# A change to a kernel

A Trainium2 kernel in raw Bass. Each change is traced through the code before it is run; then its result is given, and at the end why.

## The inputs

From the reference program:

~~~python
kernel_name = 'mk_decoder_postln_d1_seqx_r8_951b7f'
~~~

The reference program's inputs, by name, type and shape:

~~~text
x: float32 [32, 64, 256]
ctx_512: float32 [32, 64, 64]
L0_attn_Wq: float32 [256, 256]
L0_attn_Wk: float32 [256, 256]
L0_attn_Wv: float32 [256, 256]
L0_attn_Wg: float32 [256, 256]
L0_attn_Wp: float32 [256, 256]
L0_xattn_Wq: float32 [2048, 256]
L0_xattn_w_kc_q: float32 [16, 128, 192]
L0_xattn_w_kc_kv: float32 [16, 128, 64]
L0_xattn_W_qr: float32 [16, 192, 64]
L0_xattn_W_kr: float32 [16, 64, 64]
L0_xattn_Wo: float32 [256, 2048]
L0_ffn_gate_weight: float32 [32, 256]
L0_ffn_gate_up_proj: float32 [32, 192, 256]
L0_ffn_down_proj: float32 [32, 256, 96]
L0_ffn_layer_alpha: float32 []
~~~

## The kernel

This version passes the check below. Parts that the changes do not touch are left out, as marked.

~~~python
from contextlib import ExitStack
import numpy as np
import concourse.bass as bass
from concourse import mybir
F32 = mybir.dt.float32
F32R = mybir.dt.float32r
I32 = mybir.dt.int32
ALU = mybir.AluOpType
ACT = mybir.ActivationFunctionType
AX = mybir.AxisListType.X
P = 128
D = 256
KC = D // P
SEQ = 64
TOKENS = 32 * SEQ
TILES = 4
BT = TILES * P
BLOCKS = TOKENS // BT
SEQS = BT // SEQ
PAIRS = 8
DC = 64
DQ = 192
HALF = DQ // 2
EXPERTS = 32
INTER = 96
TOPK = 8
TAU = 0.05
GROUP = 4
ROWS = GROUP * INTER // P
SHARE = INTER // ROWS
GROUPS = EXPERTS // GROUP
GW = GROUP * INTER
LN_EPS = 1e-5
RMS_EPS = float(np.finfo(np.float32).eps)
RSQRT_SEED = 1597463007.0
def build(nc, a, out, c_dram):
    ctx = ExitStack()
    sb = lambda stack, name, shape, dt=F32: stack.enter_context(nc.sbuf_tensor(name, shape, dt))
    sem = lambda name: ctx.enter_context(nc.semaphore(name))
# ... lines 40 to 53 left out
    xn = sb(att, "xn", [P, TILES, D])
# ... lines 55 to 66 left out
    x1 = sb(att, "x1", [P, TILES, D])
# ... lines 68 to 73 left out
    rt = sb(att, "rt", [P, 4, TILES, EXPERTS])
# ... lines 75 to 117 left out
    GU = KC * 2 * GW
    def gate_up(w, kc, gu, j):
        o = (kc * 2 + gu) * GW + j * P
        return w[:, o:o + P]
    def down(w, j, m):
        o = GU + j * D + m * P
        return w[:, o:o + P]
    ps = ctx.enter_context(nc.psum_tensor("ps", [P, 8, 512], F32))
    bank = lambda i: ps[:, i, :]
    LOGITS = ps[:, 7, KC * P:KC * P + TILES * EXPERTS]
    LAST_LOGITS = ps[:, 4, 0:TILES * EXPERTS]
# ... lines 129 to 138 left out
    s_xn = sem("xn_ready")
    s_xt = sem("xT_in_psum")
# ... lines 141 to 148 left out
    s_x1c = sem("x1_copied")
# ... lines 150 to 152 left out
    s_qr, s_lq = sem("latent_q_in_psum"), sem("latent_q_ready")
    s_sc, s_sub, s_exp, s_nrm = sem("xscores_in_psum"), sem("shifted_ready"), sem("exp_ready"), sem("weights_ready")
    s_tp, s_at = sem("weightsT_in_psum"), sem("weightsT_ready")
    s_av, s_ct = sem("latent_ctx_in_psum"), sem("latent_ctx_ready")
    s_uo, s_r2, s_x2 = sem("xattn_out_in_psum"), sem("xattn_residual_ready"), sem("x2_ready")
    s_x2t, s_x2T = sem("x2T_in_psum"), sem("x2T_ready")
    s_lg = sem("logits_in_psum")
    s_lsub, s_lexp, s_c = sem("logits_shifted"), sem("logits_exp_ready"), sem("routing_ready")
# ... lines 161 to 173 left out
    class Own:
        def __init__(self, eng, s):
            self.eng, self.s, self.n = eng, s, 0
        def step(self, ins):
            ins.then_inc(self.s, 1)
            self.n += 1
            return self.n
        def need(self, n=None):
            self.eng.wait_ge(self.s, self.n if n is None else n)
        def restart(self):
            self.need()
            self.eng.sem_clear(self.s)
            self.n = 0
    def split_matmuls(pe, dst, l_hi, l_lo, r_hi, r_lo, first, last, check=False):
        pe.matmul(dst, l_hi, r_hi, start=first, stop=False, skip_group_check=check)
        pe.matmul(dst, l_hi, r_lo, start=False, stop=False, skip_group_check=check)
        return pe.matmul(dst, l_lo, r_hi, start=False, stop=last, skip_group_check=check)
    def rsqrt(dve, own, value, y, t):
        own.need()
        own.step(dve.tensor_scalar(y.bitcast(I32), value.bitcast(I32), -0.5, RSQRT_SEED, ALU.mult, ALU.add))
        for _ in range(4):
            own.need()
            own.step(dve.tensor_tensor(t, y, y, ALU.mult))
            own.need()
            own.step(dve.scalar_tensor_tensor(out=t, in0=t, scalar=-0.5, in1=value, op0=ALU.mult, op1=ALU.mult))
            own.need()
            own.step(dve.scalar_tensor_tensor(out=y, in0=t, scalar=1.5, in1=y, op0=ALU.add, op1=ALU.mult))
    STEPS = 2 * BLOCKS * ROWS
    NB = 2 * BLOCKS
    def place(k):
        return k // (BLOCKS * ROWS) % 2, k // ROWS % BLOCKS, k % ROWS
    cols = lambda n: slice(n * BT, (n + 1) * BT)
    def over_groups(eng, body):
        body(0, True, False)
        with eng.Fori(0, GROUPS // 2 - 2) as i:
            body(i + 1, False, False)
        body(GROUPS // 2 - 1, False, True)
    C_BANKS = (6, 7, 5, 4)
    def turn_c(pe, n):
        if n == LAST:
            pe.wait_ge(s_c, BLOCKS)
        else:
            pe.wait_ge(s_kept, 32 * LAST + 1)
        for t in range(TILES):
            src = rt[:, 3, t, :] if n == LAST else c_all[:, TILES * n + t, :]
            mm = pe.transpose(ps[0:EXPERTS, C_BANKS[n], t * P:(t + 1) * P], src, ident[:])
        mm.then_inc(s_ctp, 1)
    def cT_out(act, n):
        act.wait_ge(s_q, 24 * BLOCKS)
        act.wait_ge(s_ctp, n + 1)
        act.activation(cT[0:EXPERTS, cols(n)], ps[0:EXPERTS, C_BANKS[n], :], ACT.Copy).then_inc(s_cT, 1)
    def y_hi_out(act, n):
        src = x2T[:] if n == LAST else x2T_all[:, :, cols(n)]
        if n == LAST:
            act.wait_ge(s_x2T, 4 * BLOCKS)
        else:
            act.wait_ge(s_q, 24 * BLOCKS)
            act.wait_ge(s_kept, 32 * LAST + 1)
        act.activation(y_hi[:, :, cols(n)], src, ACT.Copy).then_inc(s_yhi, 1)
    def y_lo_out(pool, n):
        src = x2T[:] if n == LAST else x2T_all[:, :, cols(n)]
        pool.wait_ge(s_yhi, n + 1)
        pool.tensor_tensor(y_lo[:, :, cols(n)], src, y_hi[:, :, cols(n)].bitcast(F32), ALU.subtract).then_inc(s_ylo, 1)
    def f_hi_out(act, w, part):
        s = slice(part * 768, (part + 1) * 768)
        act.activation(f_hi[:, w, s], f_raw[:, w, s], ACT.Copy).then_inc(s_fhi, 1)
    def f_lo_out(pool, w, g):
        pool.wait_ge(s_fhi, g * 3 + 3)
        pool.tensor_tensor(f_lo[:, w], f_raw[:, w], f_hi[:, w].bitcast(F32), ALU.subtract).then_inc(s_flo, 1)
    TURN_C = 7
    X2_STEP, LOGITS_STEP, ROUTE_STEP = 0, 1, 2
    def ffn_scalar(act, x2T_out):
        def body(it, first, last):
            base = it * STEPS
            def hi(k):
                act.wait_ge(s_hc, base + k + 1)
                if not first or k >= 3:
                    act.wait_ge(s_d, base + k - 2)
                act.activation(h_hi[:, k % 3], hc[:, k % 2], ACT.Copy).then_inc(s_hhi, 1)
            for k in range(STEPS):
                act.wait_ge(s_g, base + k + 1)
                if not first or k >= 2:
                    act.wait_ge(s_su, base + k - 1)
                act.activation(sg[:, k % 2], bank(2 * (k % 2)), ACT.Silu).then_inc(s_sg, 1)
                if not first or k >= 1:
                    hi(k - 1)
                if first and k == X2_STEP:
                    x2T_out(LAST, 3, 7)
                if first and k == LOGITS_STEP:
                    act.wait_ge(s_lsub, BLOCKS)
                    act.activation(rt[:, 1], rt[:, 0], ACT.Exp).then_inc(s_lexp, 1)
                if first and k == 3:
                    y_hi_out(act, LAST)
                if first and k == TURN_C:
                    cT_out(act, LAST)
                if 4 <= k < 7:
                    if k == 4:
                        act.wait_ge(s_fload[1], it * 32 + 32)
                    f_hi_out(act, 1, k - 4)
                if 14 <= k < 17 and not last:
                    if k == 14:
                        act.wait_ge(s_fload[0], it * 32 + 64)
                        act.wait_ge(s_d, base + STEPS // 2)
                    f_hi_out(act, 0, k - 14)
            if last:
                hi(STEPS - 1)
        over_groups(act, body)
    def ffn_pool(pool):
        y_lo_out(pool, LAST)
        def body(it, first, last):
            f_lo_out(pool, 1, 2 * it + 1)
            if not last:
                f_lo_out(pool, 0, 2 * it + 2)
        over_groups(pool, body)
    def ffn_sync(sp, keep_x2):
        def load(w, g):
            sp.dma_start(f_raw[:, w, 0:GU], a["L0_ffn_gate_up_proj"][g]).then_inc(s_fload[w], 16)
            sp.dma_start(f_raw[:, w, GU:], a["L0_ffn_down_proj"][g]).then_inc(s_fload[w], 16)
        def load_c(w, g, n):
            rows = c_dram[g, :, cols(n)].unsqueeze(1).broadcast_to((GROUP, SHARE, BT))
            sp.dma_start(cb[:, w, cols(n)], rows).then_inc(s_cb[w][n], 16)
        def store_c(n):
            sp.wait_ge(s_cT, n + 1)
            sp.dma_start(c_dram.rearrange("g e t -> (g e) t")[:, cols(n)], cT[0:EXPERTS, cols(n)]).then_inc(s_cdram, 16)
            sp.wait_ge(s_cdram, 16 * n + 16)
            load_c(0, 0, n)
            load_c(1, 1, n)
        sp.wait_ge(s_qr, PAIRS * BLOCKS)
        sp.wait_ge(s_q, 24 * BLOCKS)
        sp.wait_ge(s_kept, 32 * LAST + 1)
        load(0, 0)
# ... lines 305 to 317 left out
        for n in range(BLOCKS):
            sp.wait_ge(s_res, TILES * (n + 1))
            sp.dma_start(out[n], res[:, n]).then_inc(s_out, 16)
        sp.wait_ge(s_out, 16 * BLOCKS)
    FINAL_BANKS = (4, 4, 0, 2)
    FINAL_STEP = 19
    def ffn_vector(dve, own, shift_logits, route):
        dve.sem_inc(s_acc, 1)
        def final_norm(n, part):
# ... lines 327 to 346 left out
            def lo(k):
                dve.wait_ge(s_hhi, base + k + 1)
                if not first or k >= 3:
                    dve.wait_ge(s_d, base + k - 2)
                dve.tensor_tensor(h_lo[:, k % 3], hc[:, k % 2], h_hi[:, k % 3].bitcast(F32), ALU.subtract)\
                    .then_inc(s_hlo, 1)
            def accumulate(nb):
                n = nb % BLOCKS
                if first and nb == LAST:
                    dve.wait_ge(s_kept, 32 * LAST + 17)
                dve.wait_ge(s_d, base + ROWS * (nb + 1))
                dve.wait_ge(s_acc, it * NB + nb + 1)
                dve.tensor_tensor(acc[:, :, cols(n)], acc[:, :, cols(n)], ps[:, 6:8, :], ALU.add).then_inc(s_acc, 1)
# ... lines 360 to 387 left out
    def ffn_tensor(pe, turn_x2, logits):
        def body(it, first, last):
            base = it * STEPS
            def up(k):
# ... lines 392 to 398 left out
                if first and k == 0:
                    pe.wait_ge(s_sub, 4 * BLOCKS)
                if first and k == 1:
                    pe.wait_ge(s_at, 4 * BLOCKS)
                if not first or k >= 2:
                    pe.wait_ge(s_su, base + k - 1)
# ... lines 405 to 409 left out
            def dn(k):
                w, n, j = place(k)
                pe.wait_ge(s_hlo, base + k + 1)
                if first and k == 0:
                    pe.wait_ge(s_r2, 4 * BLOCKS)
                    pe.wait_ge(s_x2T, 4 * BLOCKS)
                if j == 0:
                    pe.wait_ge(s_acc, it * NB + k // ROWS + 1)
                for m in range(KC):
                    mm = split_matmuls(pe, bank(6 + m), down(f_hi[:, w], j, m), down(f_lo[:, w], j, m),
                                       h_hi[:, k % 3], h_lo[:, k % 3], j == 0, j == ROWS - 1)
                mm.then_inc(s_d, 1)
            def turn_out(n):
                pe.wait_ge(s_acc, GROUPS * BLOCKS - BLOCKS + n + 2)
                if n == 1:
                    pe.wait_ge(s_res, TILES)
                if n >= 2:
                    pe.wait_ge(s_su, GROUPS * BLOCKS * ROWS + n - LAST)
                f = FINAL_BANKS[n]
                for t in range(TILES):
                    for m in range(KC):
                        c = n * BT + t * P
                        mm = pe.transpose(ps[:, f + t // 2, (t % 2) * D + m * P:(t % 2) * D + (m + 1) * P],
                                          acc[:, m, c:c + P], ident[:])
                mm.then_inc(s_ft, 1)
            for k in range(STEPS):
                up(k)
                if not first or k >= 2:
                    dn(k - 2)
                if first and k == X2_STEP:
                    pe.wait_ge(s_x2T, 4 * BLOCKS - 1)
                    turn_x2(LAST, 3, 7)
                if first and k == LOGITS_STEP:
                    logits(LAST, LAST_LOGITS)
                if first and k == TURN_C:
                    turn_c(pe, LAST)
                if last and k == FINAL_STEP:
                    turn_out(0)
                if last and k == FINAL_STEP + 3:
                    turn_out(1)
            if last:
# ... lines 451 to 456 left out
    LAST = BLOCKS - 1
    def over_blocks(eng, linear, pairs, cross):
        linear(0)
        pairs(0, False, True)
        with eng.Fori(0, LAST - 1) as b:
            cross(b, True)
            pairs(b + 1, True, True)
        cross(LAST - 1, True)
        pairs(LAST, True, False)
        cross(LAST, False)
    @block.sync
    def _(sp):
        def load_x(b):
            sp.dma_start(xb[:], a["x"][b]).then_inc(s_xb, 16)
        def load_kv(b):
            for h in range(2):
                sp.dma_start(kv[64 * h:64 * h + 64, :, :], a["ctx_512"][b]).then_inc(s_kv, 16)
# ... lines 474 to 498 left out
        def keep_x2(b):
            sp.wait_ge(s_x2T, 4 * b + 4)
            sp.dma_start(x2T_all[:, :, bass.ts(b, BT)], x2T[:]).then_inc(s_kept, 16)
        def keep_c(b):
            sp.wait_ge(s_c, b + 1)
            sp.dma_start(c_all[:, bass.ts(b, TILES), :], rt[:, 3, :, :]).then_inc(s_kept, 16)
        def next_kv(b):
            sp.wait_ge(s_bd, 2 * b + 2)
            load_kv(b + 1)
        def next_x(b):
            sp.wait_ge(s_r1, 2 * b + 2)
            load_x(b + 1)
# ... lines 511 to 521 left out
    def _(pool):
# ... lines 523 to 527 left out
        def rope_kv(b):
            pool.wait_ge(s_kv, 32 * b + 32)
            for lo, src in ((0, 32), (32, 0)):
                sink = ropek[:, 1, lo:lo + 32].unsqueeze(1).broadcast_to((P, SEQS, 32))
                pool.tensor_tensor(kt[:, :, lo:lo + 32], kv[:, :, src:src + 32], sink, ALU.mult).then_inc(s_kprod, 1)
            pool.wait_ge(s_kprod, 3 * b + 2)
            pool.tensor_tensor(kv[:], kv[:], cosk, ALU.mult).then_inc(s_kprod, 1)
        def diagonal(b):
            pool.wait_ge(s_kprod, 3 * b + 3)
            for h in range(2):
                r = slice(64 * h, 64 * h + 64)
                if h:
                    pool.wait_ge(s_bd, 2 * b + 1)
                pool.tensor_tensor(bd[r, :, 64 * h:64 * h + 64], kv[r], kt[r], ALU.add).then_inc(s_bd, 1)
            pool.wait_ge(s_bd, 2 * b + 2)
        def linear(b):
            rope_kv(b)
            diagonal(b)
        def pairs(b, later, following):
            if later:
                pool.wait_ge(s_uo, 4 * b)
            for p in range(PAIRS):
                for k in range(3):
                    pool.wait_ge(s_rp, 24 * b + 3 * p + k + 1)
                    if p >= 2 and k == 0:
                        pool.wait_ge(s_qr, 8 * b + p - 1)
                    pool.tensor_tensor(roped[:, p % 2, k], prod[:, 2 * k], prod[:, 2 * k + 1], ALU.add)\
                        .then_inc(s_rope, 1)
        def cross(b, following):
            if following:
                rope_kv(b + 1)
                pool.wait_ge(s_seqfree, b + 1)
                diagonal(b + 1)
            else:
                for n in range(LAST):
                    y_lo_out(pool, n)
                    if n == 0:
                        f_lo_out(pool, 0, 0)
# ... lines 566 to 568 left out
    def _(act):
        def squares(b):
            act.wait_ge(s_xb, 16 * b + 16)
            for t in range(TILES):
                act.activation(xn[:, t], xb[:, t], ACT.Square, accum_out=ss[:, t:t + 1]).then_inc(s_ss, 1)
        def xT_hi_out(b, m, s_in, s_done):
            act.wait_ge(s_in, 2 * b + m + 1)
            act.activation(xT_hi[:, m], bank((6, 7)[m]), ACT.Copy).then_inc(s_done, 1)
        def tanh(b, i):
            act.wait_ge(s_pj, 8 * b + i + 1)
            act.activation(qkgv[:, (0, 1, 2, 3, 6, 7, 4, 5)[i]], bank(6 + i % 2), ACT.Tanh, scale=0.5).then_inc(s_th, 1)
        def x2T_out(b, t, f):
            act.wait_ge(s_x2t, 4 * b + t + 1)
            if t == 0:
                act.wait_ge(s_kept, 32 * b + 1)
            act.activation(x2T[:, :, t * P:(t + 1) * P],
                           ps[:, f, 0:KC * P].rearrange("p (c s) -> p c s", c=KC), ACT.Copy).then_inc(s_x2T, 1)
        def bdT_out(b, i):
            act.wait_ge(s_bdt, 2 * b + i + 1)
            act.activation(bdT[:, 4 * i:4 * i + 4, :].rearrange("p s n -> p (s n)"), bank(6 + i), ACT.Copy)\
                .then_inc(s_bdT, 1)
        def a_hi_out(k):
            p, kc = k // KC, k % KC
            act.wait_ge(s_aps, k + 1)
            act.activation(a_hi[:, kc, p, :], ps[:, k % 4, 0:384], ACT.Copy).then_inc(s_ahi, 1)
        def linear(b):
            squares(b)
            act.wait_ge(s_raw0, 64)
            for i in range(4):
                act.activation(w_hi[:, i], raw_w[i], ACT.Copy).then_inc(s_whi, 1)
            xT_hi_out(b, 0, s_xt, s_xthi)
            xT_hi_out(b, 1, s_xt, s_xthi)
            tanh(b, 0)
            tanh(b, 1)
            for p in range(PAIRS):
                act.wait_ge(s_mps, p + 1)
                act.activation(m_w[:, p, :], ps[:, 4 + p % 2, 0:384], ACT.Copy).then_inc(s_m, 1)
            for i in range(2, 8):
                tanh(b, i)
            for k in range(12):
                a_hi_out(k)
            for p in range(PAIRS):
                act.wait_ge(s_ups, p + 1)
                act.activation(u_w[:, p, :], ps[:, 4 + p % 2, 0:D], ACT.Copy).then_inc(s_u, 1)
            xT_hi_out(b, 0, s_x1t, s_x1hi)
            xT_hi_out(b, 1, s_x1t, s_x1hi)
            for k in range(12, 16):
                a_hi_out(k)
            bdT_out(b, 0)
            bdT_out(b, 1)
        def pairs(b, later, following):
            act.wait_ge(s_x1, 4 * b + 4)
            if later:
                x2T_out(b - 1, 3, 7)
            act.activation(x1[:], xn[:], ACT.Copy).then_inc(s_x1c, 1)
            if later:
                act.wait_ge(s_lsub, b)
                act.activation(rt[:, 1], rt[:, 0], ACT.Exp).then_inc(s_lexp, 1)
            for p in range(PAIRS):
                act.wait_ge(s_qr, 8 * b + p + 1)
                act.activation(lq[:, p], bank(6 + p % 2), ACT.Copy).then_inc(s_lq, 1)
                if following and p == 1:
                    act.wait_ge(s_x1c, b + 1)
                    squares(b + 1)
        def cross(b, following):
            n = b + 1
            def expo(t):
                act.wait_ge(s_sub, 4 * b + t + 1)
                act.activation(e[:, t % 2], e[:, t % 2], ACT.Exp).then_inc(s_exp, 1)
            def turned(t):
                act.wait_ge(s_tp, 4 * b + t + 1)
                act.activation(at[:, t % 2], ps[:, 2:4, :].rearrange("p k (r s) -> p (k r) s", s=P), ACT.Copy)\
                    .then_inc(s_at, 1)
            def context(t):
                for h in range(2):
                    act.wait_ge(s_av, 8 * b + 2 * t + h + 1)
                    act.activation(ct[:, :, 64 * h:64 * h + 64], bank(4 + h).rearrange("p (r s) -> p r s", s=SEQ),
                                   ACT.Copy).then_inc(s_ct, 1)
            xout = lambda t: x2T_out(b, t, 5 if following else 7)
            if following:
                xT_hi_out(n, 0, s_xt, s_xthi)
                xT_hi_out(n, 1, s_xt, s_xthi)
                expo(0)
                tanh(n, 0)
                expo(1)
                tanh(n, 1)
                turned(0)
                tanh(n, 2)
                context(0)
                tanh(n, 3)
                expo(2)
                tanh(n, 4)
                turned(1)
                tanh(n, 5)
                context(1)
                tanh(n, 6)
                expo(3)
                xout(0)
                tanh(n, 7)
                turned(2)
                context(2)
                xout(1)
                turned(3)
                context(3)
                xT_hi_out(n, 0, s_x1t, s_x1hi)
                xT_hi_out(n, 1, s_x1t, s_x1hi)
                bdT_out(n, 0)
                bdT_out(n, 1)
                xout(2)
            else:
                expo(0)
                expo(1)
                for m in range(LAST):
                    cT_out(act, m)
                turned(0)
                context(0)
                y_hi_out(act, 0)
                expo(2)
                turned(1)
                context(1)
                act.wait_ge(s_fload[0], 32)
                f_hi_out(act, 0, 0)
                expo(3)
                xout(0)
                turned(2)
                f_hi_out(act, 0, 1)
                context(2)
                f_hi_out(act, 0, 2)
                xout(1)
                turned(3)
                y_hi_out(act, 1)
                context(3)
                xout(2)
                y_hi_out(act, 2)
        over_blocks(act, linear, pairs, cross)
        ffn_scalar(act, x2T_out)
    @block.vector
    def _(dve):
        own = Own(dve, s_own_v)
        bc = lambda x, n: x.unsqueeze(2).broadcast_to((P, x.shape[1], n))
        def norm_rows(src, t0, n, s_done):
            for t in range(t0, t0 + n):
# ... lines 711 to 722 left out
        def rms(b):
            dve.wait_ge(s_ss, 4 * b + 4)
            own.need()
            own.step(dve.tensor_scalar(nt[:, 0], ss, 1.0 / D, RMS_EPS, ALU.mult, ALU.add))
            rsqrt(dve, own, nt[:, 0], nt[:, 1], nt[:, 2])
            own.need()
            for t in range(TILES):
                dve.tensor_scalar(xn[:, t], xb[:, t], nt[:, 1, t:t + 1], None, ALU.mult).then_inc(s_xn, 1)
        def xT_lo_out(b, m, s_in, s_done):
            dve.wait_ge(s_in, 2 * b + m + 1)
            dve.tensor_tensor(xT_lo[:, m], bank(6 + m), xT_hi[:, m].bitcast(F32), ALU.subtract).then_inc(s_done, 1)
        def silu(b, i):
            dve.wait_ge(s_th, 8 * b + i + 1)
            dst = qkgv[:, (0, 1, 2, 3, 6, 7)[i]]
            dve.scalar_tensor_tensor(out=dst, in0=dst, scalar=1.0, in1=bank(6 + i % 2), op0=ALU.add, op1=ALU.mult)\
                .then_inc(s_pa, 1)
        def masked(b):
            dve.wait_ge(s_st, b + 1)
            dve.tensor_tensor(st[:].rearrange("p (t n) -> p t n", n=P), bank(6).rearrange("p (t n) -> p t n", n=P),
                              mask[:].unsqueeze(1).broadcast_to((P, TILES, P)), ALU.mult).then_inc(s_sm, 1)
        def gated(b, m):
            dve.wait_ge(s_ot, 2 * b + m + 1)
            dve.scalar_tensor_tensor(out=gT[:, m], in0=gT[:, m], scalar=1.0, in1=bank((7, 6)[m]),
                                     op0=ALU.add, op1=ALU.mult).then_inc(s_og, 1)
        def residual1(b, i):
            dve.wait_ge(s_y, 2 * b + i + 1)
            dve.scalar_tensor_tensor(
                out=xn[:, 2 * i:2 * i + 2], in0=bank(7 - i).rearrange("p (t n) -> p t n", n=D), scalar=1.0 / 16,
                in1=xb[:, 2 * i:2 * i + 2], op0=ALU.mult, op1=ALU.add).then_inc(s_r1, 1)
        def norm1(b):
            dve.wait_ge(s_r1, 2 * b + 2)
            own.need()
            norm_rows(xn, 0, TILES, s_x1)
        def a_lo_out(k):
            p, kc = k // KC, k % KC
            dve.wait_ge(s_ahi, k + 1)
            dve.tensor_tensor(a_lo[:, kc, p, :], ps[:, k % 4, 0:384], a_hi[:, kc, p, :].bitcast(F32), ALU.subtract)\
                .then_inc(s_alo, 1)
# ... lines 761 to 791 left out
        def times(dst, src, table, r=slice(0, P), o=slice(0, P)):
            return dve.tensor_tensor(
                t64(prod[o, dst, :]), t64(ps[r, src, :]),
                ropeq[r, table, :].unsqueeze(1).broadcast_to((r.stop - r.start, SEQS, SEQ)), ALU.mult)
        def pairs(b, later, following):
            own.need()
            for p in range(PAIRS):
                if following and p == 6:
                    rms(b + 1)
                f = 3 * (p % 2)
                for k in range(3):
                    if p >= 1:
                        dve.wait_ge(s_rope, 24 * b + 3 * p - 2 + k)
                    if k < 2:
                        dve.wait_ge(s_q, 24 * b + 3 * p + 2)
                        times(2 * k, f + k, 2 * k)
                        times(2 * k + 1, f + 1 - k, 2 * k + 1).then_inc(s_rp, 1)
                    else:
                        dve.wait_ge(s_q, 24 * b + 3 * p + 3)
                        times(4, f + 2, 4)
                        times(5, f + 2, 5, slice(64, 128), slice(0, 64))
                        times(5, f + 2, 5, slice(0, 64), slice(64, 128)).then_inc(s_rp, 1)
                if later and p == 0:
                    shift_logits(b - 1, LOGITS)
                if later and 1 <= p < 4:
                    route(b - 1, p - 1)
            own.restart()
        heads = lambda ap: ap.rearrange("p (h l) -> p h l", l=SEQ)
        def shift(b, t):
            dve.wait_ge(s_sc, 4 * b + t + 1)
            if t == 0:
                dve.wait_ge(s_rope, 24 * b + 24)
            if t >= 2:
                dve.wait_ge(s_tp, 4 * b + t - 1)
            sc = ps[:, 0:2, :].rearrange("p k (h l) -> p (k h) l", l=SEQ)
            own.need()
            own.step(dve.tensor_reduce(mx[:, t % 2], sc, AX, ALU.max))
            own.need()
            dve.tensor_tensor(heads(e[:, t % 2]), sc, bc(mx[:, t % 2], SEQ), ALU.subtract).then_inc(s_sub, 1)
        def normalise(b, t):
            dve.wait_ge(s_exp, 4 * b + t + 1)
            own.need()
            own.step(dve.tensor_reduce(sm[:, 0], heads(e[:, t % 2]), AX, ALU.add))
            own.need()
            own.step(dve.reciprocal(sm[:, 1], sm[:, 0]))
            own.need()
            dve.tensor_tensor(heads(e[:, t % 2]), heads(e[:, t % 2]), bc(sm[:, 1], SEQ), ALU.mult).then_inc(s_nrm, 1)
        def residual2(b, t, f):
            dve.wait_ge(s_uo, 4 * b + t + 1)
            if t == 0:
                dve.wait_ge(s_x1c, b + 1)
            dve.tensor_tensor(x1[:, t], ps[:, f, 0:D], x1[:, t], ALU.add).then_inc(s_r2, 1)
        def norm2(b, t):
            dve.wait_ge(s_r2, 4 * b + t + 1)
            own.need()
            norm_rows(x1, t, 1, s_x2)
# ... lines 848 to 850 left out
        def tt(o, x, y, op):
            own.need()
            own.step(dve.tensor_tensor(o, x, y, op))
        def red(o, x, op):
            own.need()
            own.step(dve.tensor_reduce(o, x, AX, op))
        def shift_logits(b, place):
            lg = place.rearrange("p (t x) -> p t x", x=EXPERTS)
            dve.wait_ge(s_lg, b + 1)
            red(row(0), lg, ALU.max)
            own.need()
            dve.tensor_tensor(r0, lg, rb(0), ALU.subtract).then_inc(s_lsub, 1)
        def route(b, part):
            if part == 0:
                dve.wait_ge(s_lexp, b + 1)
                red(row(1), r1, ALU.add)
                own.need()
                own.step(dve.reciprocal(row(2), row(1)))
                tt(r0, r1, rb(2), ALU.mult)
                own.need()
                for t in range(TILES):
                    own.step(dve.max(top[:, t, :], r0[:, t]))
                own.need()
                for t in range(TILES):
                    own.step(dve.match_replace(r1[:, t], top[:, t, :], r0[:, t], -1.0))
                own.need()
                own.step(dve.scalar_tensor_tensor(out=r2, in0=r1, scalar=0.0, in1=r0, op0=ALU.is_lt, op1=ALU.mult))
            elif part == 1:
                red(row(0), r2, ALU.add)
                own.step(dve.tensor_tensor(row(3), top[:, :, 7], neg.broadcast_to((P, TILES)), ALU.mult))
                own.step(dve.tensor_scalar(rs[:, 4, 0:1], neg, -1.0, 1.0, ALU.mult, ALU.add))
                own.need()
                own.step(dve.tensor_scalar(row(1), row(0), 1e-12, None, ALU.max))
                own.step(dve.scalar_tensor_tensor(out=row(3), in0=top[:, :, 0], scalar=rs[:, 4, 0:1], in1=row(3),
                                                  op0=ALU.mult, op1=ALU.add))
                own.need()
                own.step(dve.reciprocal(row(2), row(1)))
                own.step(dve.tensor_tensor(r1, r0, rb(3), ALU.is_equal))
                own.need()
                own.step(dve.tensor_tensor(r2, r2, rb(2), ALU.mult))
                own.step(dve.tensor_tensor(r1, r1, rev_index[:].unsqueeze(1).broadcast_to((P, TILES, EXPERTS)),
                                           ALU.mult))
                red(row(5), r1, ALU.max)
                own.step(dve.tensor_scalar(r0, r2, alpha[:, 0:1], None, ALU.mult))
                tt(r1, r1, rb(5), ALU.is_equal)
                tt(r1, r1, r2, ALU.mult)
            else:
                red(row(6), r0, ALU.max)
                own.need()
                own.step(dve.tensor_scalar(row(7), row(6), TAU, None, ALU.is_lt))
                own.step(dve.scalar_tensor_tensor(out=r2, in0=r0, scalar=TAU, in1=r2, op0=ALU.is_ge, op1=ALU.mult))
                tt(r1, r1, rb(7), ALU.mult)
                tt(r2, r2, r1, ALU.add)
                red(row(0), r2, ALU.add)
                own.need()
                own.step(dve.tensor_scalar(row(1), row(0), 1e-12, None, ALU.max))
                own.need()
                own.step(dve.reciprocal(row(2), row(1)))
                own.need()
                dve.wait_ge(s_kept, 32 * b + 1)
                dve.tensor_tensor(r3, r2, rb(2), ALU.mult).then_inc(s_c, 1)
        def cross(b, following):
            n = b + 1
            if following:
                shift(b, 0)
                xT_lo_out(n, 0, s_xthi, s_xtlo)
                xT_lo_out(n, 1, s_xthi, s_xtlo)
                shift(b, 1)
                normalise(b, 0)
                silu(n, 0)
                silu(n, 1)
                normalise(b, 1)
                silu(n, 2)
                silu(n, 3)
                shift(b, 2)
                silu(n, 4)
                residual2(b, 0, 4)
                normalise(b, 2)
                silu(n, 5)
                norm2(b, 0)
                shift(b, 3)
                residual2(b, 1, 4)
                normalise(b, 3)
                masked(n)
                norm2(b, 1)
                gated(n, 0)
                gated(n, 1)
                residual1(n, 0)
                residual1(n, 1)
                residual2(b, 2, 4)
                norm1(n)
                xT_lo_out(n, 0, s_x1hi, s_x1lo)
                xT_lo_out(n, 1, s_x1hi, s_x1lo)
                norm2(b, 2)
                residual2(b, 3, 4)
                norm2(b, 3)
            else:
                shift(b, 0)
                shift(b, 1)
                normalise(b, 0)
                normalise(b, 1)
                shift(b, 2)
                residual2(b, 0, 6)
                normalise(b, 2)
                norm2(b, 0)
                shift(b, 3)
                residual2(b, 1, 6)
                normalise(b, 3)
                norm2(b, 1)
                residual2(b, 2, 6)
                norm2(b, 2)
                residual2(b, 3, 6)
                norm2(b, 3)
# ... lines 964 to 966 left out
    def _(pe):
        def turn_x(b, m, s_in, s_done):
            for t in range(TILES):
                pe.wait_ge(s_in, 4 * b + t + 1)
                mm = pe.transpose(ps[:, 6 + m, t * P:(t + 1) * P], xn[:, t, m * P:(m + 1) * P], ident[:])
            mm.then_inc(s_done, 1)
        def projection(b, i):
            w, m = (0, 1, 2, 3)[i // 2], i % 2
            if i == 0:
                pe.wait_ge(s_xtlo, 2 * b + 2)
            if i >= 2:
                pe.wait_ge(s_pa, 6 * b + i - 1)
            if w == 2:
                for t in (2 * m, 2 * m + 1):
                    s = slice(t * P, (t + 1) * P)
                    for kc in range(KC):
                        mm = split_matmuls(pe, ps[:, 6 + m, (t % 2) * D:(t % 2 + 1) * D], xT_hi[:, kc, s],
                                           xT_lo[:, kc, s], w_hi[:, w, kc, :], w_lo[:, w, kc, :],
                                           kc == 0, kc == KC - 1)
            else:
                s = slice(m * P, (m + 1) * P)
                for kc in range(KC):
                    mm = split_matmuls(pe, bank(6 + m), w_hi[:, w, kc, s], w_lo[:, w, kc, s], xT_hi[:, kc, :],
                                       xT_lo[:, kc, :], kc == 0, kc == KC - 1)
            mm.then_inc(s_pj, 1)
        def self_scores(b):
            pe.wait_ge(s_th, 8 * b + 7)
            for t in range(TILES):
                s = slice(t * P, (t + 1) * P)
                for kc in range(KC):
                    mm = pe.matmul(ps[:, 6, s], kT[:, kc, s], qT[:, kc, s], start=kc == 0, stop=kc == KC - 1)
            mm.then_inc(s_st, 1)
        def self_context(b, m):
            if m == 0:
                pe.wait_ge(s_th, 8 * b + 8)
                pe.wait_ge(s_pa, 6 * b + 6)
                pe.wait_ge(s_sm, b + 1)
            for t in range(TILES):
                s = slice(t * P, (t + 1) * P)
                mm = pe.matmul(ps[:, 7 - m, s], v[:, t, m * P:(m + 1) * P], st[:, s], start=True, stop=True)
            mm.then_inc(s_ot, 1)
        def attn_out(b, i):
            pe.wait_ge(s_og, 2 * b + 2)
            for t in (2 * i, 2 * i + 1):
                for kc in range(KC):
                    mm = pe.matmul(ps[:, 7 - i, (t % 2) * D:(t % 2 + 1) * D], gT[:, kc, t * P:(t + 1) * P],
                                   wp[:, kc, :], start=kc == 0, stop=kc == KC - 1)
            mm.then_inc(s_y, 1)
        def turn_kv(b, i):
            pe.wait_ge(s_bd, 2 * b + 2)
            pe.wait_ge(s_x1lo, 2 * b + i + 1)
            for q in range(4 * i, 4 * i + 4):
                mm = pe.transpose(ps[:, 6 + i, (q % 4) * P:(q % 4 + 1) * P], bd[:, q, :], ident[:])
            mm.then_inc(s_bdt, 1)
        def fold_m():
            pe.wait_ge(s_raw2, 8 * 16)
            for p in range(PAIRS):
                if p >= 2:
                    pe.wait_ge(s_m, p - 1)
                for t in range(3):
                    mm = pe.matmul(ps[:, 4 + p % 2, t * P:(t + 1) * P], l_qr[:, p, t, :], r_kr[:, p, :],
                                   start=True, stop=True)
                mm.then_inc(s_mps, 1)
# ... lines 1030 to 1044 left out
        def fold_u():
            pe.wait_ge(s_raw3, 32)
            pe.wait_ge(s_m, PAIRS)
            for p in range(PAIRS):
                if p >= 2:
                    pe.wait_ge(s_u, p - 1)
                for h in range(2):
                    mm = pe.matmul(ps[64 * h:64 * h + 64, 4 + p % 2, 0:D], raw_kv[:, 2 * p + h, :],
                                   raw_wo[:, 2 * p + h, :], start=True, stop=True)
                mm.then_inc(s_ups, 1)
        def turn_x2(b, t, f):
            pe.wait_ge(s_x2, 4 * b + t + 1)
            for m in range(KC):
                mm = pe.transpose(ps[:, f, m * P:(m + 1) * P], x1[:, t, m * P:(m + 1) * P], ident[:])
            mm.then_inc(s_x2t, 1)
        def logits(b, place):
            pe.wait_ge(s_x2T, 4 * b + 4)
            for t in range(TILES):
                for kc in range(KC):
                    mm = pe.matmul(place[:, t * EXPERTS:(t + 1) * EXPERTS], x2T[:, kc, t * P:(t + 1) * P],
                                   gate_w[:, kc, :], start=kc == 0, stop=kc == KC - 1)
            mm.then_inc(s_lg, 1)
        def linear(b):
# ... lines 1068 to 1086 left out
            turn_x(b, 0, s_x1, s_x1t)
            turn_x(b, 1, s_x1, s_x1t)
            fold_a(12, 16)
            turn_kv(b, 0)
            turn_kv(b, 1)
            pe.wait_ge(s_u, PAIRS)
            pe.wait_ge(s_alo, PAIRS * KC)
            pe.wait_ge(s_tables, 4 * 16)
            pe.sem_inc(s_kept, 1)
        def pairs(b, later, following):
            def latent_q(p):
                if p == 0:
                    pe.wait_ge(s_bdT, 2 * b + 2)
                if p == 1 and later:
                    pe.wait_ge(s_lsub, b)
                if p >= 2:
                    pe.wait_ge(s_lq, 8 * b + p - 1)
                for k in range(3):
                    pe.wait_ge(s_rope, 24 * b + 3 * p + k + 1)
                    mm = pe.matmul(bank(6 + p % 2), m_w[:, p, k * P:(k + 1) * P], roped[:, p % 2, k, :],
                                   start=k == 0, stop=k == 2)
                mm.then_inc(s_qr, 1)
            pe.wait_ge(s_x1lo, 2 * b + 2)
            for p in range(PAIRS):
                if later and p == 1:
                    pe.wait_ge(s_bdT, 2 * b + 2)
                    turn_x2(b - 1, 3, 7)
                    pe.wait_ge(s_r2, 4 * b)
                    pe.wait_ge(s_x2T, 4 * b - 1)
                if p >= 2:
                    pe.wait_ge(s_rp, 24 * b + 3 * p - 3)
                for k in range(3):
                    s = slice(k * P, (k + 1) * P)
                    for kc in range(KC):
                        mm = split_matmuls(pe, bank(3 * (p % 2) + k), a_hi[:, kc, p, s], a_lo[:, kc, p, s],
                                           xT_hi[:, kc, :], xT_lo[:, kc, :], kc == 0, kc == KC - 1)
                    mm.then_inc(s_q, 1)
                if later and p == 1:
                    logits(b - 1, LOGITS)
                if p >= 1:
                    latent_q(p - 1)
            latent_q(PAIRS - 1)
        def cross(b, following):
            n = b + 1
            def scores(t):
                pe.wait_ge(s_rp, 24 * b + 24)
                if t >= 1:
                    pe.wait_ge(s_sub, 4 * b + t)
                for p in range(PAIRS):
                    if t == 0:
                        pe.wait_ge(s_lq, 8 * b + p + 1)
                    for h in range(2):
                        mm = pe.matmul(ps[64 * h:64 * h + 64, p // 4, (p % 4) * P:(p % 4 + 1) * P],
                                       lq[:, p, t * P + 64 * h:t * P + 64 * h + 64], bdT[:, 2 * t + h, :],
                                       start=True, stop=True)
                mm.then_inc(s_sc, 1)
            def turn(t):
                pe.wait_ge(s_nrm, 4 * b + t + 1)
                for p in range(PAIRS):
                    mm = pe.transpose(ps[:, 2 + p // 4, (p % 4) * P:(p % 4 + 1) * P], e[:, t % 2, p * P:(p + 1) * P],
                                      ident[:])
                mm.then_inc(s_tp, 1)
            def context(t):
                pe.wait_ge(s_at, 4 * b + t + 1)
                if following and t >= 1:
                    pe.wait_ge(s_r2, 4 * b + t)
                if not following and t == 0:
                    pe.wait_ge(s_cT, LAST)
                for h in range(2):
                    if following and t >= 2 and h == 1:
                        pe.wait_ge(s_x2T, 4 * b + t - 1)
                    if not following and t >= 1:
                        pe.wait_ge(s_ct, 8 * b + 2 * t)
                    pe.matmul(bank(4 + h), bd[:, 2 * t + h, :], at[:, t % 2, :, 64 * h:64 * h + 64],
                              start=True, stop=True).then_inc(s_av, 1)
            def project(t):
                f = 4 if following else 6
                pe.wait_ge(s_ct, 8 * b + 2 * t + 2)
                if not following and t >= 1:
                    pe.wait_ge(s_r2, 4 * b + t)
                for p in range(PAIRS):
                    mm = pe.matmul(ps[:, f, 0:D], ct[:, p, :], u_w[:, p, :], start=p == 0, stop=p == PAIRS - 1)
                mm.then_inc(s_uo, 1)
            def xout(t):
                if following:
                    pe.wait_ge(s_ct, 8 * b + 2 * min(t + 2, 4))
                elif t >= 1:
                    pe.wait_ge(s_x2T, 4 * b + t)
                turn_x2(b, t, 5 if following else 7)
            if following:
                scores(0)
                turn_x(n, 0, s_xn, s_xt)
                turn_x(n, 1, s_xn, s_xt)
                scores(1)
                projection(n, 0)
                projection(n, 1)
                turn(0)
                projection(n, 2)
                context(0)
                projection(n, 3)
                scores(2)
                projection(n, 4)
                turn(1)
                project(0)
                projection(n, 5)
                context(1)
                projection(n, 6)
                scores(3)
                xout(0)
                projection(n, 7)
                turn(2)
                project(1)
                self_scores(n)
                context(2)
                xout(1)
                self_context(n, 0)
                self_context(n, 1)
                turn(3)
                attn_out(n, 0)
                attn_out(n, 1)
                project(2)
                context(3)
                pe.drain().then_inc(s_seqfree, 1)
                project(3)
                turn_x(n, 0, s_x1, s_x1t)
                turn_x(n, 1, s_x1, s_x1t)
                turn_kv(n, 0)
                turn_kv(n, 1)
                xout(2)
            else:
                scores(0)
                turn_c(pe, 0)
                turn_c(pe, 1)
                scores(1)
                turn_c(pe, 2)
                turn(0)
                context(0)
                scores(2)
                turn(1)
                project(0)
                context(1)
                scores(3)
                xout(0)
                turn(2)
                project(1)
                context(2)
                xout(1)
                turn(3)
                project(2)
                context(3)
                xout(2)
                project(3)
        over_blocks(pe, linear, pairs, cross)
        ffn_tensor(pe, turn_x2, logits)
    ctx.close()
def _constants():
    f = np.float32
    c = {"ident": np.eye(P, dtype=f)}
    j, i = np.arange(P)[:, None], np.arange(P)[None, :]
    c["mask"] = ((j // SEQ == i // SEQ) & (j <= i)).astype(f)
    def table(dim):
        inv = (f(1.0) / np.power(f(10000.0), np.arange(0, dim, 2, dtype=f) / f(dim))).astype(f)
        ang = np.repeat(np.arange(SEQ, dtype=f)[:, None] * inv[None, :], 2, axis=1)
        return np.sin(ang).astype(f), np.cos(ang).astype(f)
# ... lines 1251 to 1259 left out
    c["ropek"] = np.ascontiguousarray(np.tile(np.stack([cos, sin], axis=1), (2, 1, 1))).astype(f)
    c["rev_index"] = np.tile(np.arange(EXPERTS, 0, -1, dtype=f)[None], (P, 1))
    return c
def kernel(**inputs):
# ... lines 1264 to 1286 left out
    aps = {n: nc.dram_tensor("in_" + n, v.shape, mybir.dt.from_np(v.dtype), kind="ExternalInput").ap()
           for n, v in arrays.items()}
    out = nc.dram_tensor("out", (BLOCKS, P, TILES, D), F32, kind="ExternalOutput").ap()
    c_dram = nc.dram_tensor("routing", (GROUPS, GROUP, TOKENS), F32).ap()
# ... lines 1291 to 1294 left out
~~~

## The check

Each version is built for the chip and then run in the instruction-level simulator with its race detector on. The run must end, and the outputs must be finite and agree with the reference within bounds. A version can fail by a data race, a semaphore race, a deadlock, NaN or inf, wrong values, a read of memory that it has not written, or a refusal by the build. The simulator fills memory that was never written with NaN and refuses most reads of bytes that still belong to an earlier tile.

## Change 1, to the kernel above

~~~diff
--- before.py
+++ after.py
@@ -258,7 +258,8 @@
                 if not first or k >= 1:
                     hi(k - 1)
                 if first and k == X2_STEP:
-                    x2T_out(LAST, 3, 7)
+                    x2T_out(LAST, 2, 7)
+                    x2T_out(LAST, 3, 5)
                 if first and k == LOGITS_STEP:
                     act.wait_ge(s_lsub, BLOCKS)
                     act.activation(rt[:, 1], rt[:, 0], ACT.Exp).then_inc(s_lexp, 1)
@@ -437,8 +438,10 @@
                 if not first or k >= 2:
                     dn(k - 2)
                 if first and k == X2_STEP:
-                    pe.wait_ge(s_x2T, 4 * BLOCKS - 1)
-                    turn_x2(LAST, 3, 7)
+                    pe.wait_ge(s_x2T, 4 * BLOCKS - 2)
+                    turn_x2(LAST, 2, 7)
+                    pe.wait_ge(s_ct, 8 * BLOCKS)
+                    turn_x2(LAST, 3, 5)
                 if first and k == LOGITS_STEP:
                     logits(LAST, LAST_LOGITS)
                 if first and k == TURN_C:
@@ -619,14 +622,17 @@
         def pairs(b, later, following):
             act.wait_ge(s_x1, 4 * b + 4)
             if later:
-                x2T_out(b - 1, 3, 7)
-            act.activation(x1[:], xn[:], ACT.Copy).then_inc(s_x1c, 1)
-            if later:
-                act.wait_ge(s_lsub, b)
-                act.activation(rt[:, 1], rt[:, 0], ACT.Exp).then_inc(s_lexp, 1)
+                x2T_out(b - 1, 2, 6)
+            else:
+                act.activation(x1[:], xn[:], ACT.Copy).then_inc(s_x1c, 1)
             for p in range(PAIRS):
                 act.wait_ge(s_qr, 8 * b + p + 1)
                 act.activation(lq[:, p], bank(6 + p % 2), ACT.Copy).then_inc(s_lq, 1)
+                if later and p == 0:
+                    x2T_out(b - 1, 3, 7)
+                    act.activation(x1[:], xn[:], ACT.Copy).then_inc(s_x1c, 1)
+                    act.wait_ge(s_lsub, b)
+                    act.activation(rt[:, 1], rt[:, 0], ACT.Exp).then_inc(s_lexp, 1)
                 if following and p == 1:
                     act.wait_ge(s_x1c, b + 1)
                     squares(b + 1)
@@ -650,9 +656,9 @@
                 xT_hi_out(n, 1, s_xt, s_xthi)
                 expo(0)
                 tanh(n, 0)
-                expo(1)
                 tanh(n, 1)
                 turned(0)
+                expo(1)
                 tanh(n, 2)
                 context(0)
                 tanh(n, 3)
@@ -663,18 +669,17 @@
                 context(1)
                 tanh(n, 6)
                 expo(3)
-                xout(0)
                 tanh(n, 7)
                 turned(2)
                 context(2)
+                xout(0)
+                turned(3)
                 xout(1)
-                turned(3)
                 context(3)
                 xT_hi_out(n, 0, s_x1t, s_x1hi)
                 xT_hi_out(n, 1, s_x1t, s_x1hi)
                 bdT_out(n, 0)
                 bdT_out(n, 1)
-                xout(2)
             else:
                 expo(0)
                 expo(1)
@@ -689,16 +694,15 @@
                 act.wait_ge(s_fload[0], 32)
                 f_hi_out(act, 0, 0)
                 expo(3)
-                xout(0)
                 turned(2)
                 f_hi_out(act, 0, 1)
                 context(2)
+                xout(0)
                 f_hi_out(act, 0, 2)
+                turned(3)
+                context(3)
                 xout(1)
-                turned(3)
                 y_hi_out(act, 1)
-                context(3)
-                xout(2)
                 y_hi_out(act, 2)
         over_blocks(act, linear, pairs, cross)
         ffn_scalar(act, x2T_out)
@@ -812,9 +816,11 @@
                         times(5, f + 2, 5, slice(64, 128), slice(0, 64))
                         times(5, f + 2, 5, slice(0, 64), slice(64, 128)).then_inc(s_rp, 1)
                 if later and p == 0:
+                    norm2(b - 1, 3)
+                if later and p == 1:
                     shift_logits(b - 1, LOGITS)
-                if later and 1 <= p < 4:
-                    route(b - 1, p - 1)
+                if later and 2 <= p < 5:
+                    route(b - 1, p - 2)
             own.restart()
         heads = lambda ap: ap.rearrange("p (h l) -> p h l", l=SEQ)
         def shift(b, t):
@@ -912,15 +918,15 @@
         def cross(b, following):
             n = b + 1
             if following:
-                shift(b, 0)
                 xT_lo_out(n, 0, s_xthi, s_xtlo)
                 xT_lo_out(n, 1, s_xthi, s_xtlo)
+                shift(b, 0)
+                silu(n, 0)
+                normalise(b, 0)
+                silu(n, 1)
                 shift(b, 1)
-                normalise(b, 0)
-                silu(n, 0)
-                silu(n, 1)
+                silu(n, 2)
                 normalise(b, 1)
-                silu(n, 2)
                 silu(n, 3)
                 shift(b, 2)
                 silu(n, 4)
@@ -941,9 +947,8 @@
                 norm1(n)
                 xT_lo_out(n, 0, s_x1hi, s_x1lo)
                 xT_lo_out(n, 1, s_x1hi, s_x1lo)
+                residual2(b, 3, 4)
                 norm2(b, 2)
-                residual2(b, 3, 4)
-                norm2(b, 3)
             else:
                 shift(b, 0)
                 shift(b, 1)
@@ -1097,6 +1102,8 @@
             def latent_q(p):
                 if p == 0:
                     pe.wait_ge(s_bdT, 2 * b + 2)
+                if p == 0 and later:
+                    pe.wait_ge(s_x2T, 4 * b - 1)
                 if p == 1 and later:
                     pe.wait_ge(s_lsub, b)
                 if p >= 2:
@@ -1110,9 +1117,9 @@
             for p in range(PAIRS):
                 if later and p == 1:
                     pe.wait_ge(s_bdT, 2 * b + 2)
-                    turn_x2(b - 1, 3, 7)
+                    turn_x2(b - 1, 2, 6)
                     pe.wait_ge(s_r2, 4 * b)
-                    pe.wait_ge(s_x2T, 4 * b - 1)
+                    pe.wait_ge(s_ct, 8 * b)
                 if p >= 2:
                     pe.wait_ge(s_rp, 24 * b + 3 * p - 3)
                 for k in range(3):
@@ -1121,10 +1128,12 @@
                         mm = split_matmuls(pe, bank(3 * (p % 2) + k), a_hi[:, kc, p, s], a_lo[:, kc, p, s],
                                            xT_hi[:, kc, :], xT_lo[:, kc, :], kc == 0, kc == KC - 1)
                     mm.then_inc(s_q, 1)
-                if later and p == 1:
+                if later and p == 2:
                     logits(b - 1, LOGITS)
                 if p >= 1:
                     latent_q(p - 1)
+                if later and p == 1:
+                    turn_x2(b - 1, 3, 7)
             latent_q(PAIRS - 1)
         def cross(b, following):
             n = b + 1
@@ -1153,8 +1162,8 @@
                 if not following and t == 0:
                     pe.wait_ge(s_cT, LAST)
                 for h in range(2):
-                    if following and t >= 2 and h == 1:
-                        pe.wait_ge(s_x2T, 4 * b + t - 1)
+                    if following and t == 3 and h == 1:
+                        pe.wait_ge(s_x2T, 4 * b + 2)
                     if not following and t >= 1:
                         pe.wait_ge(s_ct, 8 * b + 2 * t)
                     pe.matmul(bank(4 + h), bd[:, 2 * t + h, :], at[:, t % 2, :, 64 * h:64 * h + 64],
@@ -1169,17 +1178,19 @@
                 mm.then_inc(s_uo, 1)
             def xout(t):
                 if following:
-                    pe.wait_ge(s_ct, 8 * b + 2 * min(t + 2, 4))
-                elif t >= 1:
+                    pe.wait_ge(s_ct, 8 * b + 6)
+                if t >= 1:
                     pe.wait_ge(s_x2T, 4 * b + t)
                 turn_x2(b, t, 5 if following else 7)
             if following:
+                pe.wait_ge(s_lq, 8 * b + 7)
+                turn_x(n, 0, s_xn, s_xt)
+                pe.wait_ge(s_lq, 8 * b + 8)
+                turn_x(n, 1, s_xn, s_xt)
                 scores(0)
-                turn_x(n, 0, s_xn, s_xt)
-                turn_x(n, 1, s_xn, s_xt)
-                scores(1)
                 projection(n, 0)
                 projection(n, 1)
+                scores(1)
                 turn(0)
                 projection(n, 2)
                 context(0)
@@ -1192,18 +1203,18 @@
                 context(1)
                 projection(n, 6)
                 scores(3)
-                xout(0)
                 projection(n, 7)
                 turn(2)
                 project(1)
                 self_scores(n)
                 context(2)
-                xout(1)
+                xout(0)
                 self_context(n, 0)
                 self_context(n, 1)
                 turn(3)
                 attn_out(n, 0)
                 attn_out(n, 1)
+                xout(1)
                 project(2)
                 context(3)
                 pe.drain().then_inc(s_seqfree, 1)
@@ -1212,7 +1223,6 @@
                 turn_x(n, 1, s_x1, s_x1t)
                 turn_kv(n, 0)
                 turn_kv(n, 1)
-                xout(2)
             else:
                 scores(0)
                 turn_c(pe, 0)
@@ -1226,15 +1236,14 @@
                 project(0)
                 context(1)
                 scores(3)
-                xout(0)
                 turn(2)
                 project(1)
                 context(2)
-                xout(1)
+                xout(0)
                 turn(3)
                 project(2)
                 context(3)
-                xout(2)
+                xout(1)
                 project(3)
         over_blocks(pe, linear, pairs, cross)
         ffn_tensor(pe, turn_x2, logits)
~~~

### Trace

1. Hunks in order.
- ffn_scalar k==0: x2T_out(LAST,2,7), then (LAST,3,5), in place of (3,7).
- ffn_tensor k==0: s_x2T wait 4*BLOCKS-2, turn 2 to bank 7, s_ct wait 8*BLOCKS, turn 3 to bank 5.
- ACT pairs: chunk 2 from bank 6 at the top; chunk 3 from bank 7, the x1 copy, s_x1c and the Exp after lq[0].
- ACT cross: expo(1) after turned(0); xout(0), xout(1) later; xout(2) gone, in both branches.
- DVE pairs: norm2(b-1,3) at p=0, shift_logits at p=1, route at p=2..4.
- DVE cross: xT_lo first, shift/silu/normalise reordered, residual2(3) before norm2(2), norm2(3) removed.
- PE pairs: latent_q(0) waits s_x2T 4b-1; turn 2 to bank 6; s_ct 8b replaces s_x2T; logits at p=2; turn 3 to bank 7 after latent_q(0).
- PE context: the s_x2T wait only at t=3, h=1. PE xout: s_ct 8b+6 and s_x2T 4b+t. PE cross: s_lq waits, turn_x before scores(0), xouts moved.

2. Counts for s_x2t, s_x2T and s_x2. Block b gives chunks 0 and 1 in cross(b), 2 and 3 in pairs(b+1) or FFN step 0. PE and ACT use the same chunk order, so values run 4b+1..4b+4. DVE s_x2: norm2 0,1,2 in cross(b), norm2(3) in pairs(b+1), or all in cross(LAST). `pe.wait_ge(s_x2, 4*b+t+1)` matches each chunk.

3. Does cross(0), following, deadlock at its start? PE waits s_lq 7 and 8, produced by ACT pairs; turns xn (rms ran at DVE p=6), issues scores(0), then projection 0 waits s_xtlo 2n+2. ACT does xT_hi first and DVE xT_lo first, so this arrives. DVE shift(0) gets s_sc 1; ACT expo(0), tanh 0, tanh 1 follow. PE scores(1) needs s_sub 1. turn(0) needs normalise(0), behind silu 0 and expo(0), both available. ACT turned(0) follows tanh(1); projection(1) precedes it on PE.

4. Middle of cross(0). ACT expo(1) needs shift(1), after silu(1), which needs tanh(1): done earlier. PE projection(2) needs silu(0); ACT tanh(2) is after expo(1). normalise(1) is behind silu(2), which needs tanh(2). scores(2) needs s_sub 2. projection(4) needs silu(2), turn(1) needs normalise(1). DVE shift(2) needs s_sc 3 and s_tp 1; residual2(0) needs project(0), behind turn(1) and context(0). projection(5) needs silu(3), before residual2(0). scores(3) needs projection(6), silu(4) and context(1), whose r2 wait is residual2(0). projection(7) needs silu(5), behind expo(2). No cycle.

5. End of cross(0). PE context(2) needs turned(2); ACT reaches it after expo(3) and tanh(7), both supplied. xout(0) needs s_ct 6, from ACT context(2), which ACT performs before its own xout(0). Turn 3 comes next and ACT turned(3) is next too. PE attn_out needs gated, after norm2(1). xout(1) needs x2T 1 and norm2(1). ACT context(3) is after xout(1), PE context(3) likewise; its r2 3 wait needs residual2(2), after residual1 and project(2). residual2(3) follows the last xT_lo on DVE; those need ACT xT_hi after context(3), and PE's turn_x after project(3). project(3) waits ct 8, not residual2(3). It runs through.

6. Is bank 5 safe without the t=2 wait? No x2 chunk of this block is in bank 5 before context(2). context(2) h=1 follows project(1), whose `s_ct, 8*b+2*t+2` covers the read of context(1). xout(0) then waits s_ct 8b+6, xout(1) waits s_x2T 4b+1, and context(3) h=1 waits s_x2T 4b+2. Bank 4: project and context alternate behind s_ct and s_r2. Both banks are covered.

7. Banks in pairs(1). p=0 uses banks 0-2: shift(3) is behind s_x1lo 4, turned(3) behind context(3). p=1: s_bdT 4 frees banks 6 and 7; turn 2 writes bank 6. Banks 3-5 need residual2(3) (s_r2 4), the copies of context(3) (s_ct 8), and x2T 2, observed in context(3). latent_q(0) overwrites bank 6 after s_x2T 3, the copy of chunk 2. Turn 3 into bank 7 needs s_x2 4: DVE p=0 times need only s_q 27, already issued. logits waits s_x2T 4, so the copy has left bank 7 before columns 256..383 are written. latent_q(1) waits s_lsub 1, after DVE finished reading logits.

8. Could the p=1 shift_logits lock pairs? PE p=2 needs s_rp 27, DVE's p=0. DVE p=1 times need s_q 30 and s_rope 25..27; pool supplies those from p=0. Then DVE waits s_lg, from PE p=2, free of DVE p=1's follow-up. ACT after lq[0] waits x2t 4 and lsub 1, both coming. Pool p=2 needs s_qr 9, pool p=3 s_qr 10. DVE p=2 times need pool p=1; route part 0 needs lexp, given by ACT. Route's last part at p=4 precedes rms at p=6. pairs(2) repeats this, and so does pairs(3), there without rms.

9. Does x1 survive? The x1 copy for block b overwrites chunk 3 of b-1. `x2T_out(b - 1, 3, 7)` precedes it on ACT and waits s_x2t 4b, attached to the last transpose; norm2(3) is behind that by s_x2. The copy's source xn holds norm1(b) until squares(b+1), which waits s_x1c b+1, and ACT waited s_x1 4b+4. residual2(b,0) waits s_x1c. All x1 hazards close.

10. x2T: x2T_out(b,0) waits s_kept 32b+1, covering both kept DMAs of b-1; the logits read is closed by ACT's s_lsub wait. The order in which SP issues the keeps is left out; their needed counts still arrive in pairs(b+1). The own counter: norm2(3) steps before `own.restart()`, so loop entries stay at n=0. The scratch of norm_rows is left out; its operations stay on DVE.

11. turn_x before scores(0): bank 6 was last read by lq[6] (s_lq 8b+7), bank 7 by lq[7]. xT_hi and xT_lo are overwritten only after turn_x completes, and matmuls complete in program order, so the pairs projections have read them. scores(0) keeps its own s_rp wait for banks 0 and 1. ct: each PE project(t) precedes context(t+1), whose s_av lets ACT overwrite it.

12. cross(3), last. xout(0) writes bank 7 with no own wait; `pe.wait_ge(s_cT, LAST)` in context(0) already covered the read of cT there. project(0) in bank 6 falls under the same wait. ACT's sequence context(2), xout(0), turned(3), context(3), xout(1) matches PE's context(2), xout(0), turn(3), project(2), context(3), xout(1). xout(1) waits x2T 13 and s_x2 14; DVE norm2(1) depends only on project(1) and earlier work. project(3) waits r2 15 and ct 32.

13. FFN step 0. PE up(0) (partly left out) precedes the turns; ACT's silu(0) precedes its two copies. s_x2T 14 frees bank 7; turn 2 raises s_x2t to 15. s_ct 32 frees bank 5; turn 3 raises it to 16. Bank 4 logits wait x2T 16 and ct 32 has passed. dn(0) at k=2 waits r2 16 and x2T 16 before banks 6 and 7. turn_c(LAST) uses bank 4 after s_c 4. y_hi_out(LAST) waits x2T 16. y_hi 1 and 2, needed from k=3, come earlier on ACT.

14. Weighing: no cycle, conflict or count mismatch appears. The riskiest access is the delayed x1 copy over chunk 3, closed by `act.wait_ge(s_x2t, 4 * b + t + 1)` in x2T_out ahead of it; next is bank 6 under latent_q(0), closed by `pe.wait_ge(s_x2T, 4 * b - 1)`. The remaining risk lies in left-out scratch and aliasing. The forecast is that the version passes.

Verdict before the run: it passes the check (chance of passing: 84 in 100).

### Result

The version passed the check.

## Why change 1 passed

A near version failed with a data race:

~~~text
PsumBankConflict: PSUM bank conflict (core 0): PE WRITE(ps) and the earlier Activation READ(ps) both use PSUM bank 6, partitions 0-31, and nothing orders them: the earlier instruction is Activation instruction #66 and engine PE is only synchronized with Activation instructions through #65.
Prior Instruction I-745 : ACT Activation wait:S[latent_q_in_psum]>=7 out=[dt.float32@lq_set+3072:[[4096, 128], [1, 512]]] in=[dt.float32@ps_set+3072:[[4096, 128], [1, 512]], 0, 1, 0] func=ActivationFunctionType.Copy  update:S[latent_q_ready]++1
[cut]
~~~

From that version to this one:

~~~diff
--- before.py
+++ after.py
@@ -1184,4 +1184,5 @@
                 turn_x2(b, t, 5 if following else 7)
             if following:
+                pe.wait_ge(s_lq, 8 * b + 7)
                 turn_x(n, 0, s_xn, s_xt)
                 pe.wait_ge(s_lq, 8 * b + 8)
~~~

The easiest place to break is the head of `cross` in its `following` branch. Before the change, `scores(0)` stood first and waited `s_lq` up to 8b+8 (at `t == 0`, `8 * b + p + 1` for p = 0..7). That covered ACT's reads of banks 6 and 7 before `turn_x` wrote them. With `turn_x(n, 0, s_xn, s_xt)` now ahead of it, the last cover from `latent_q(7)` is `s_lq` 8b+6, which ends at `lq[5]`. `lq[6]` still reads bank 6.

The near version lacks only `pe.wait_ge(s_lq, 8 * b + 7)`, and its message fits. The Activation instruction waits `latent_q_in_psum` >= 7, so it is the b = 0 copy of `lq[:, 6]` out of bank 6 (`ps_set+3072`, 6 × 512). PE is synchronized through #65, likely the `lq[5]` copy, and the reader is #66. The PE writer is not printed; it is likely the first transpose of `turn_x(n, 0, ...)`. Its `s_xn` wait does not help, since `rms(b + 1)` does not depend on `lq[6]`.

The rule, two engines unordered on one PSUM bank and quadrant, comes from the message and from the Trainium skill's PSUM page. Bank 7 is kept by `pe.wait_ge(s_lq, 8 * b + 8)`. The missing wait on a chip: not run; the page describes a hardware error and wrong data there.

The trace in hindsight. The forecast was right. Step 11 decided it: it ties bank 6 to `lq[6]` with 8b+7, the line that separates this version from the near one, and bank 7 to `lq[7]`. Step 14 ranks the x1 copy first, though the near run shows the head of `cross` to be the thin place.

Step 5 is false in "Turn 3 comes next": on PE `self_context(n, 0)` and `self_context(n, 1)` stand between `xout(0)` and `turn(3)`. No cycle follows, since `masked(n)` does not wait on `turned(3)`.

Step 10 rested on left-out lines, for the SP order of the keeps and the scratch of `norm_rows`; step 13 did in part, for `up`. The pass settles these for the simulated run only.

To carry over. When PE work is moved ahead of a block whose waits also released its PSUM banks, list the last reader of each bank and check that a wait reaching that reader's count still stands before the first write.
